# A change to a kernel

A Trainium2 kernel in raw Bass. Each change is traced through the code before it is run; then its result is given, and at the end why.

## The inputs

The reference program's inputs, by name, type and shape:

~~~text
x: float32 [32, 128, 128]
cond_1024: float32 [32, 128]
ctx_1024: float32 [32, 77, 128]
mask_BxS_bf0: bool [32, 128]
mask_BxS2_bf0: bool [32, 77]
L0_xcond_q_mu: float32 [1, 1, 128]
L0_xcond_q_logsig: float32 [1, 1, 128]
L0_xcond_lnkv_g: float32 [128]
L0_xcond_lnkv_b: float32 [128]
L0_xcond_lnq_g: float32 [128]
L0_xcond_lnq_b: float32 [128]
L0_xcond_lnm_g: float32 [128]
L0_xcond_lnm_b: float32 [128]
L0_xcond_lnp_g: float32 [128]
L0_xcond_lnp_b: float32 [128]
L0_xcond_wk: float32 [128, 128]
L0_xcond_bk: float32 [128]
L0_xcond_wv: float32 [128, 128]
L0_xcond_bv: float32 [128]
L0_xcond_wq: float32 [128, 128]
L0_xcond_bq: float32 [128]
L0_xcond_wu: float32 [128, 128]
L0_xcond_bu: float32 [128]
L0_xcond_w1: float32 [128, 128]
L0_xcond_b1: float32 [128]
L0_xcond_w2: float32 [128, 128]
L0_xcond_b2: float32 [128]
L0_ffn_Wq: float32 [128, 256]
L0_ffn_bq: float32 [256]
L0_ffn_bn_gamma: float32 [32]
L0_ffn_bn_beta: float32 [32]
L0_ffn_sub_key0: float32 [32, 16]
L0_ffn_sub_key1: float32 [32, 16]
L0_ffn_expert_down: float32 [128, 128]
L0_ffn_expert_up: float32 [128, 128]
L1_xcond_attn1_wq: float32 [128, 1024]
L1_xcond_attn1_wk: float32 [128, 1024]
L1_xcond_attn1_wv: float32 [128, 1024]
L1_xcond_attn1_wo: float32 [1024, 128]
L1_xcond_attn1_bo: float32 [128]
L1_xcond_attn2_wq: float32 [128, 1024]
L1_xcond_attn2_wk: float32 [128, 1024]
L1_xcond_attn2_wv: float32 [128, 1024]
L1_xcond_attn2_wo: float32 [1024, 128]
L1_xcond_attn2_bo: float32 [128]
L1_xcond_ff_w1: float32 [128, 1024]
L1_xcond_ff_b1: float32 [1024]
L1_xcond_ff_w2: float32 [512, 128]
L1_xcond_ff_b2: float32 [128]
L1_xcond_norm1_w: float32 [128, 256]
L1_xcond_norm1_b: float32 [256]
L1_xcond_norm2_w: float32 [128, 256]
L1_xcond_norm2_b: float32 [256]
L1_xcond_norm3_w: float32 [128, 256]
L1_xcond_norm3_b: float32 [256]
L1_ffn_W_qkv: float32 [128, 384]
L1_ffn_b_qkv: float32 [384]
L1_ffn_W_gate: float32 [128, 8]
L1_ffn_b_gate: float32 [8]
L1_ffn_W_experts: float32 [8, 128, 128]
L1_ffn_b_experts: float32 [8, 128]
L2_xcond_W: float32 [128, 128]
L2_xcond_kernel: float32 [256, 384]
L2_xcond_recurrent_kernel: float32 [128, 384]
L2_xcond_bias: float32 [384]
L2_ffn_gate_w: float32 [128, 8]
L2_ffn_gate_b: float32 [8]
L2_ffn_w1: float32 [8, 128, 512]
L2_ffn_b1: float32 [8, 512]
L2_ffn_w2: float32 [8, 512, 128]
L2_ffn_b2: float32 [8, 128]
L3_xcond_n1_w: float32 [6, 256, 128]
L3_xcond_n1_b: float32 [6, 256]
L3_xcond_n2_w: float32 [6, 256, 128]
L3_xcond_n2_b: float32 [6, 256]
L3_xcond_n3_w: float32 [6, 256, 128]
L3_xcond_n3_b: float32 [6, 256]
L3_xcond_qkv_w: float32 [6, 384, 128]
L3_xcond_so_w: float32 [6, 128, 128]
L3_xcond_cq_w: float32 [6, 128, 128]
L3_xcond_ck_w: float32 [6, 128, 128]
L3_xcond_cv_w: float32 [6, 128, 128]
L3_xcond_co_w: float32 [6, 128, 128]
L3_xcond_f1_w: float32 [6, 512, 128]
L3_xcond_f1_b: float32 [6, 512]
L3_xcond_f2_w: float32 [6, 128, 512]
L3_xcond_f2_b: float32 [6, 128]
L3_ffn_W_fc: float32 [512, 128]
L3_ffn_ln_w: float32 [512]
L3_ffn_ln_b: float32 [512]
L3_ffn_W_proj: float32 [128, 512]
~~~

## The kernel

This version passes the check below. Parts that the changes do not touch are left out, as marked.

~~~python
from contextlib import ExitStack
import numpy as np
import concourse.bass as bass
from concourse import mybir
SECTIONS = "ACDEFGHI"
F32 = mybir.dt.float32
U8 = mybir.dt.uint8
BF16 = mybir.dt.bfloat16
F16 = mybir.dt.float16
ALU = mybir.AluOpType
ACT = mybir.ActivationFunctionType
AX = mybir.AxisListType
B = 32
S = 128
D = 128
CL = 77
U = 4
# ... lines 18 to 22 left out
QUAD = 4
ROWS = QUAD * HD
# ... lines 25 to 31 left out
SIGNALS = [
    "loaded", "loaded_q", "stored", "vector_step", "scalar_step", "pool_step",
    "var_ready", "rstd_ready", "z_ready", "zT_done", "xnT_ready",
    "scores_done", "shifted", "exp_done", "turned", "pT_ready", "pv_done", "o_normed",
    "proj_done", "proj_read", "k_done", "k_read", "v_done", "v_read", "q_done", "q_read",
    "rope_done", "spread", "o_turned", "oT_ready", "mix_done", "mix_added",
    "hid_done", "hid_ready", "ffn_done", "ffn_added", "gate_done", "gate_ready",
    "upd_done", "upd_ready", "sums_ready", "weights_ready", "out_read", "expert_done", "expert_ready", "x_ready", "gram_done",
    "peaks_turned", "half_peaked", "shift_ready", "again_done", "o_read", "o_flipped",
# ... lines 41 to 46 left out
        self.eng, self.sem, self.n = eng, sem, 0
# ... lines 48 to 51 left out
def build(nc, dram, out):
    with ExitStack() as ctx:
        def sb(name, shape, dt=F32, scope=ctx):
            return scope.enter_context(nc.sbuf_tensor(name, shape, dt))
        sem = {name: ctx.enter_context(nc.semaphore(name)) for name in SIGNALS}
# ... lines 57 to 76 left out
        xs = sb("xs", [S, U, D])
# ... lines 78 to 85 left out
        own_row = sb("own_row", [128, QUAD])
        peak = sb("peak", [128, NH])
        peak_parts = sb("peak_parts", [128, 128], BF16)
        shift = sb("shift", [128, QUAD, S], BF16)
        den = sb("den", [128, NH])
        oT = sb("oT", [128, QUAD * S])
        bias_raw = sb("bias_raw", [3, EXPERTS * D])
        bias_part = sb("bias_part", [3, 2, EXPERTS * D], BF16)
        ps = ctx.enter_context(nc.psum_tensor("ps", [128, 8, 512], F32))
# ... lines 95 to 98 left out
            for u in range(n):
                last = nc.vector.bn_stats(stats[0:rows, u, :], src(u))
            step(last)
            for u in range(n):
                last = nc.vector.bn_aggr(mv[0:rows, u, :], stats[0:rows, u, :])
            step(last)
            nc.vector.tensor_scalar(veps[0:rows, 0:n], mv[0:rows, 0:n, 1], LN_EPS, None, ALU.add).then_inc(sem["var_ready"], 1)
            dve.wait_ge(sem["rstd_ready"], r + 1)
            for u in range(n):
                last = nc.vector.tensor_scalar(dst(u), src(u), mv[0:rows, u, 0:1], rstd[0:rows, u:u + 1],
                                               ALU.subtract, ALU.mult)
            return last
        def ln_pool(pool, r, rows=128, n=U):
            pool.wait_ge(sem["var_ready"], r + 1)
            nc.gpsimd.tensor_tensor(rstd[0:rows, 0:n], veps[0:rows, 0:n], neghalf[0:rows, 0:n],
                                    ALU.pow).then_inc(sem["rstd_ready"], 1)
        def turn_rows(pe, r, bank=0, rows=128):
            pe.wait_ge(sem["z_ready"], r + 1)
            for u in range(U):
                last = nc.tensor.transpose(ps[:, bank, u * rows:(u + 1) * rows], zn[0:rows, u, 0:D],
                                           ident[0:rows, 0:rows])
# ... lines 120 to 166 stand in the diff
                                                q_of(u)[rows(r), :], start=False, stop=True, skip_group_check=True)
                last.then_inc(sem["again_done"], 1)
            def values(u, half):
                N = first + u
                if half == 0:
                    ready_values(u)
                pe.wait_ge(sem["exp_done"], 2 * N + half + 1)
                if half == 0 and N >= 1:
                    pe.wait_ge(sem["o_normed"], N)
                for c in range(2):
                    r = 2 * half + c
                    for s in range(QUAD):
                        last = nc.tensor.matmul(ps[PAD_COLS * s:PAD_COLS * (s + 1), FLAT, r * S:(r + 1) * S], vt_of(u)[0:keys, QUAD * r + s, :],
                                                e[0:keys, half, (QUAD * c + s) * S:(QUAD * c + s + 1) * S], start=True, stop=True,
                                                skip_group_check=True)
                last.then_inc(sem["pv_done"], 1)
            def flip(u):
                pe.wait_ge(sem["o_read"], first + u + 1)
                for r in range(QUAD):
                    last = nc.tensor.transpose(ps[:, FLAT, r * S:(r + 1) * S], oT[:, r * S:(r + 1) * S], ident[:, :])
                last.then_inc(sem["o_flipped"], 1)
            scores(0)
# ... lines 189 to 202 stand in the diff
            values(units - 1, 0)
            values(units - 1, 1)
            if meanwhile:
                meanwhile(units)
            flip(units - 1)
        def small_vector(dve, step, first, units, keys, o_of, meanwhile=None):
            by_group = lambda t: t.rearrange("p (r s) -> p r s", s=QUAD)
            parts = peak_parts[:].rearrange("p (r k) -> p r k", k=ROWS)
            def peaks(u):
                dve.wait_ge(sem["scores_done"], first + u + 1)
                for half in range(2):
                    view = ps[:, 2 * half:2 * half + 2, :].rearrange("p b (s k) -> p (b s) k", s=QUAD)[:, :, 0:keys]
                    last = nc.vector.tensor_reduce(peak[:, HL * half:HL * (half + 1)], view, AX.X, ALU.max, negate=True)
                    if half == 0:
                        last.then_inc(sem["half_peaked"], 1)
                step(last)
            def split_peaks(u):
                step(nc.vector.tensor_copy(parts[:, :, 0:QUAD], by_group(peak[:])))
                nc.vector.tensor_tensor(parts[:, :, QUAD:2 * QUAD], by_group(peak[:]), parts[:, :, 0:QUAD],
                                        ALU.subtract).then_inc(sem["peaks_ready"], 1)
            def spread_peaks(u):
                dve.wait_ge(sem["peaks_turned"], first + u + 1)
                nc.vector.tensor_tensor(shift[:], ps[:, PEAKS, 0:S].unsqueeze(1).broadcast_to([128, QUAD, S]),
                                        own_row[:].unsqueeze(2).broadcast_to([128, QUAD, S]), ALU.mult).then_inc(sem["shift_ready"], 1)
            def norm(u):
                dve.wait_ge(sem["o_flipped"], first + u + 1)
                p = ps[:, FLAT, :].rearrange("p (h d) -> p h d", d=PAD_COLS)
                step(nc.vector.reciprocal(den[:], p[:, :, HD]))
                nc.vector.tensor_tensor(o_of(u).rearrange("p (h d) -> p h d", d=HD), p[:, :, 0:HD],
                                        den[:].unsqueeze(2).broadcast_to([128, NH, HD]), ALU.mult).then_inc(sem["o_normed"], 1)
# ... lines 233 to 243 stand in the diff
            norm(units - 1)
        def small_scalar(act, first, units, keys, low=None, meanwhile=None):
            def exponential(u, half):
                N = first + u
                act.wait_ge(sem["again_done"], N + 1)
                if N >= 1:
                    act.wait_ge(sem["pv_done"], 2 * N + half - 1)
                nc.scalar.activation(e[0:keys, half, :], ps[0:keys, AGAIN[half]:AGAIN[half] + 2, :].rearrange("p b t -> p (b t)"), ACT.Exp,
                                     bias=low(u) if low else 0.0).then_inc(sem["exp_done"], 1)
            def flatten(u):
                N = first + u
                act.wait_ge(sem["pv_done"], 2 * N + 2)
                if N >= 1:
                    act.wait_ge(sem["o_flipped"], N)
                nc.scalar.activation(oT[:], ps[:, FLAT, :], ACT.Copy).then_inc(sem["o_read"], 1)
            for u in range(units):
                if u:
                    flatten(u - 1)
                if meanwhile:
                    meanwhile(u, 0)
                exponential(u, 0)
                exponential(u, 1)
                if meanwhile:
                    meanwhile(u, 1)
            flatten(units - 1)
            if meanwhile:
                meanwhile(units, 0)
# ... lines 271 to 328 left out
        def stage_slots():
            with ExitStack() as st:
# ... lines 331 to 342 left out
                def each(name, shape, first=None):
                    return [first or sb(f"A_{name}0", shape, scope=st), *(sb(f"A_{name}{j}", shape, scope=st) for j in range(1, J))]
# ... lines 345 to 384 left out
                        step = Steps(dve, sem["vector_step"])
# ... lines 386 to 395 left out
                with nc.Fori(0, NG // J) as g2:
                    with nc.Block() as block:
                        @block.vector
                        def _(dve):
                            step = Steps(dve, sem["vector_step"])
# ... lines 401 to 435 left out
                            for it in range(3):
# ... lines 437 to 443 left out
                                for j in range(J):
                                    ar, attn = ars[j], attns[j]
                                    dve.wait_ge(sem["exp_done"], at(it, j))
# ... lines 447 to 456 left out
                                                            ur4.unsqueeze(3).broadcast_to([128, 2, 2, D]), ALU.mult).then_inc(sem["o_normed"], 1)
# ... lines 458 to 485 left out
                        def _(act):
# ... lines 487 to 496 left out
                            for it in range(3):
# ... lines 498 to 503 left out
                                for j in range(J):
                                    act.wait_ge(sem["shifted"], at(it, j))
                                    nc.scalar.activation(attns[j][:], attns[j][:], ACT.Exp, scale=float(D) ** 0.5).then_inc(sem["exp_done"], 1)
                                for j in range(J):
                                    act.wait_ge(sem["o_turned"], at(it, j))
                                    turned(j, "bv").then_inc(sem["oT_ready"], 1)
# ... lines 510 to 516 left out
                        def _(pe):
# ... lines 518 to 540 left out
                            for it in range(3):
# ... lines 542 to 558 left out
                                    pe.wait_ge(sem["o_normed"], at(it, j))
# ... lines 560 to 562 left out
                                for j in range(J):
                                    pe.wait_ge(sem["oT_ready"], at(it, j))
# ... lines 565 to 581 left out
        def stage_product_keys():
            QH, KEYS, HALF, TOP, E = 8, 32, 16, 4, D
# ... lines 584 to 587 left out
            with ExitStack() as st:
# ... lines 589 to 638 left out
                        step = Steps(dve, sem["vector_step"])
# ... lines 640 to 706 left out
                with nc.Block() as block:
                    at = lambda N: (N // U, N % U, N % 2)
                    @block.vector
                    def _(dve):
                        step = Steps(dve, sem["vector_step"])
# ... lines 712 to 746 left out
                        def soften(N):
                            b = N % 2
                            dve.wait_ge(sem["exp_done"], N + 1)
# ... lines 750 to 756 left out
                            first = ex[:, b].rearrange("p (h a) k -> p h a k", a=2)[:, :, 0, 4:KEYS]
                            nc.vector.tensor_reduce(tail[:, b:b + 1], first, AX.XY, ALU.add).then_inc(sem["tail_ready"], 1)
# ... lines 759 to 815 left out
                    def _(act):
                        def take(g):
                            act.wait_ge(sem["zT_done"], g + 1)
                            nc.scalar.activation(nT[:, g % 2, :], ps[:, 4, :], ACT.Copy).then_inc(sem["xnT_ready"], 1)
# ... lines 820 to 825 left out
                        def exponential(N):
# ... lines 827 to 831 left out
                            nc.scalar.activation(ex[:, b], cand[:, b, :, 0:KEYS], ACT.Exp).then_inc(sem["exp_done"], 1)
                        def collect(g):
                            act.wait_ge(sem["o_turned"], g + 1)
                            nc.scalar.activation(yT[:], ps[:, 5, :], ACT.Copy).then_inc(sem["oT_ready"], 1)
# ... lines 836 to 849 left out
                    def _(pe):
# ... lines 851 to 880 left out
                        def mix(g):
# ... lines 882 to 887 left out
                            pe.wait_ge(sem["oT_ready"], g + 1)
# ... lines 889 to 917 left out
        def copy_job(eng, k, dst, src):
            eng.wait_ge(sem["proj_done"], k + 1)
            if k % 2 == 0:
                nc.scalar.activation(dst, src, ACT.Copy).then_inc(sem["q_read"], 1)
            else:
                nc.vector.tensor_copy(dst, src).then_inc(sem["k_read"], 1)
        def stage_block():
            W, INNER, NB = D // 2, NH * D // 2, NH // 2
            with ExitStack() as st:
# ... lines 927 to 980 left out
                        step = Steps(dve, sem["vector_step"])
# ... lines 982 to 1016 left out
                with nc.Block() as block:
                    @block.tensor
                    def _(pe):
# ... lines 1020 to 1043 left out
                        def attend(s):
# ... lines 1045 to 1084 left out
                            if s > 0:
                                pe.wait_ge(sem["mix_added"], s)
# ... lines 1087 to 1111 left out
                        def widen(s):
# ... lines 1113 to 1122 left out
                            pe.wait_ge(sem["mix_added"], s)
# ... lines 1124 to 1144 left out
                    def _(act):
# ... lines 1146 to 1155 left out
                        def attend(s):
                            m, keys = attention(s), keys_of(s)
                            N0 = NU * m
                            def take_values(*cs):
                                for c in cs:
                                    act.wait_ge(sem["v_done"], 8 * m + c + 1)
                                    nc.scalar.activation(vv[0:keys, c // 2, (c % 2) * 8:(c % 2 + 1) * 8, :],
                                                         ps[0:keys, 4 + c % 4, :].rearrange("p (h d) -> p h d", d=W), ACT.Copy).then_inc(sem["v_read"], 1)
                            def exponential(n):
                                act.wait_ge(sem["shifted"], N0 + n + 1)
                                at = weights(N0 + n)[:, 0:HL * keys]
                                nc.scalar.activation(at, at, ACT.Exp, scale=W ** -0.5).then_inc(sem["exp_done"], 1)
                            def take_turned(n):
# ... lines 1169 to 1171 left out
                                for b in range(2):
                                    act.wait_ge(sem["turned"], 2 * N + b + 1)
                                    nc.scalar.activation(pT[0:keys, n % 2, 4 * b:4 * b + 4, :],
                                                         ps[0:keys, TURN + b, :].rearrange("p (h s) -> p h s", h=4),
                                                         ACT.Copy).then_inc(sem["pT_ready"], 1)
                            def take_out(n):
                                u, half = n // 2, n % 2
                                act.wait_ge(sem["pv_done"], N0 + n + 1)
                                nc.scalar.activation(oT[:, 4 * half:4 * half + 4, u * S:(u + 1) * S],
                                                     ps[:, OUT + n % 2, :].rearrange("p (c t) -> p c t", c=4), ACT.Copy).then_inc(sem["out_read"], 1)
# ... lines 1182 to 1214 left out
                    def _(dve):
                        step = Steps(dve, sem["vector_step"])
                        def join(s):
                            dve.wait_ge(sem["mix_done"], s + 1)
                            mine = rows(phases[s][0])
                            nc.vector.tensor_tensor(mine, mine, per(OUT), ALU.add).then_inc(sem["mix_added"], 1)
                            dve.wait_ge(sem["mix_added"], s + 1)
# ... lines 1222 to 1246 left out
                        def attend(s):
# ... lines 1248 to 1260 left out
                            def sums(n):
                                N = N0 + n
                                dve.wait_ge(sem["exp_done"], N + 1)
# ... lines 1264 to 1332 left out
        def stage_attn_experts():
            with ExitStack() as st:
# ... lines 1335 to 1348 left out
                km = sb("E_km", [D, 2, QUAD, U * S], scope=st)
                heads = sb("E_heads", [D, QUAD], scope=st)
# ... lines 1351 to 1371 left out
                        step = Steps(dve, sem["vector_step"])
# ... lines 1373 to 1391 left out
                with nc.Block() as block:
# ... lines 1393 to 1398 left out
                    def _(pe):
# ... lines 1400 to 1455 left out
                        def ready(u):
# ... lines 1457 to 1464 left out
                            if u % U == 0:
                                pe.wait_ge(sem["masked_a"], QUAD * g + 2)
                        def ready_values(u):
                            if u % U == 0:
                                pe.wait_ge(sem["spread"], u // U + 1)
                        small_tensor(pe, 0, B, S, lambda u: qr[:, u * S:(u + 1) * S],
                                     lambda u: km[:, (u // U) % 2, :, (u % U) * S:(u % U + 1) * S],
                                     lambda u: vt[:, (u // U) % 2, u % U], None, ready, ready_values)
                    @block.scalar
                    def _(act):
                        def take(g):
                            act.wait_ge(sem["zT_done"], g + 1)
                            nc.scalar.activation(nT[:, g % 2, :], ps[:, LOGITS, :], ACT.Copy).then_inc(sem["xnT_ready"], 1)
# ... lines 1478 to 1483 left out
                        def take_rows(g):
                            act.wait_ge(sem["v_done"], g + 1)
                            nc.scalar.activation(vr[:, g * U:(g + 1) * U, :], per(VALUE), ACT.Copy).then_inc(sem["v_read"], 1)
# ... lines 1487 to 1489 left out
                        def mask(g, m):
                            if m == (2 if g == 0 else 0):
                                act.wait_ge(sem["k_read"], g + 1)
                            nc.scalar.activation(km[:, g % 2, m, :], kr[:, mine(g)], ACT.Copy, scale=heads[:, m:m + 1]).then_inc(sem["masked_a"], 1)
                        def during(u, part):
                            if part == 1 and u % U < 2 and u + U < B:
                                mask(u // U + 1, 2 * (u % U))
                                mask(u // U + 1, 2 * (u % U) + 1)
# ... lines 1498 to 1511 left out
                        small_scalar(act, 0, B, S, None, during)
                    @block.vector
                    def _(dve):
                        step = Steps(dve, sem["vector_step"])
# ... lines 1516 to 1523 left out
                                                               ALU.subtract, ALU.mult)
                            last.then_inc(sem["z_ready"], 1)
                        def centre_gates(g):
                            dve.wait_ge(sem["gate_done"], g + 1)
                            step(nc.vector.tensor_reduce(gsum[:], per(LOGITS, EXPERTS), AX.X, ALU.max))
                            nc.vector.tensor_tensor(g8, per(LOGITS, EXPERTS), over(gsum), ALU.subtract).then_inc(sem["cand_ready"], 1)
                        def pick(g):
                            dve.wait_ge(sem["gate_ready"], g + 1)
                            step(nc.vector.tensor_reduce(gsum[:], g8, AX.X, ALU.add))
                            step(nc.vector.reciprocal(gsum[:], gsum[:]))
                            step(nc.vector.tensor_tensor(g8, g8, over(gsum), ALU.mult))
                            for u in range(U):
                                last = nc.vector.max(gbest[:, u, :], gates[:, u, 0:EXPERTS])
                            step(last)
                            step(nc.vector.memset(gbest[:, :, 2:8], PAD))
                            for u in range(U):
                                last = nc.vector.match_replace(gleft[:, u, :], gbest[:, u, :], gates[:, u, :], TAKEN)
                            step(last)
                            step(nc.vector.scalar_tensor_tensor(out=picked[:, g % 2], in0=gleft[:, :, 0:EXPERTS], scalar=0.5 * TAKEN, in1=g8,
                                                                op0=ALU.is_lt, op1=ALU.mult))
                        def mask_first():
                            dve.wait_ge(sem["k_read"], 1)
                            for m in range(2):
                                nc.vector.tensor_scalar(km[:, 0, m, :], kr[:, mine(0)], heads[:, m:m + 1], None, ALU.mult).then_inc(sem["masked_v"], 1)
                        def during(u):
                            if u % U == 2 and u > U:
                                g = u // U - 1
                                dve.wait_ge(sem["o_normed"], U * g + U)
                                xg = x_all[:, g * U:(g + 1) * U, :]
                                step(nc.vector.tensor_tensor(xg, xg, o8[:], ALU.add))
                        normalise(0)
                        normalise(1)
                        centre_gates(0)
                        pick(0)
                        for g in range(NG):
                            for x in range(EXPERTS):
                                j = EXPERTS * g + x
                                dve.wait_ge(sem["expert_done"], j + 1)
                                for u in range(U):
                                    row = x_all[:, g * U + u, :]
                                    last = nc.vector.scalar_tensor_tensor(out=row, in0=per(j % 4)[:, u, :], scalar=picked[:, g % 2, u, x:x + 1],
                                                                          in1=row, op0=ALU.mult, op1=ALU.add)
                                last.then_inc(sem["expert_ready"], 1)
                                dve.wait_ge(sem["expert_ready"], j + 1)
                                if x == NORMAL_AT and g + 2 < NG:
                                    normalise(g + 2)
                                if x == CENTRE_AT and g + 1 < NG:
                                    centre_gates(g + 1)
                                if x == PICK_AT and g + 1 < NG:
                                    pick(g + 1)
                                if x == NORMAL_AT and g + 1 == NG:
                                    mask_first()
                        small_vector(dve, step, 0, B, S, lambda u: o8[:, u % U, :], during)
                        dve.wait_ge(sem["o_normed"], B)
# ... lines 1578 to 1590 left out
        def stage_gru():
            CH, CB = 2, B // 2
            RUN = 32
            with ExitStack() as st:
# ... lines 1595 to 1633 left out
                with nc.Block() as block:
# ... lines 1635 to 1640 left out
                        step = Steps(dve, sem["vector_step"])
# ... lines 1642 to 1722 left out
                    def _(act):
                        def take(g):
# ... lines 1725 to 1727 left out
                            nc.scalar.activation(zzT[:, g % 2, :], ps[:, 2 + g % 2, :], ACT.Copy).then_inc(sem["xnT_ready"], 1)
# ... lines 1729 to 1739 left out
                with nc.Fori(0, S // RUN) as n:
                    with nc.Block() as block:
# ... lines 1742 to 1747 left out
                        def _(pe):
# ... lines 1749 to 1767 left out
                            def turn_weights(k):
                                pe.wait_ge(sem["exp_done"], k + 1)
# ... lines 1770 to 1806 left out
                            step = Steps(dve, sem["vector_step"])
# ... lines 1808 to 1893 left out
                        def _(act):
                            def exponentials(k):
                                c = k % CH
                                act.wait_ge(sem["cand_ready"], k + 1)
                                nc.scalar.activation(ex[:, c, :], turned_bank(k)[0:CB, 0:CL], ACT.Exp, bias=nm[:, c:c + 1]).then_inc(sem["exp_done"], 1)
# ... lines 1899 to 1928 left out
        def stage_moe():
            with ExitStack() as st:
# ... lines 1931 to 1955 left out
                        step = Steps(dve, sem["vector_step"])
# ... lines 1957 to 1971 left out
                with nc.Block() as block:
# ... lines 1973 to 1975 left out
                    def _(pe):
# ... lines 1977 to 1993 left out
                        for m, (g, x) in enumerate(pairs):
# ... lines 1995 to 2002 left out
                            if m >= 2:
                                pe.wait_ge(sem["mix_added"], m - 1)
# ... lines 2005 to 2023 left out
                    def _(act):
                        def take(g):
                            act.wait_ge(sem["zT_done"], g + 1)
                            nc.scalar.activation(nT[:, g % 2, :], ps[:, TURN, :], ACT.Copy).then_inc(sem["xnT_ready"], 1)
# ... lines 2028 to 2042 left out
                    def _(dve):
                        step = Steps(dve, sem["vector_step"])
# ... lines 2045 to 2084 left out
                        for m, (g, x) in enumerate(pairs):
# ... lines 2086 to 2097 left out
                            last.then_inc(sem["mix_added"], 1)
                            dve.wait_ge(sem["mix_added"], m + 1)
# ... lines 2100 to 2111 left out
        def stage_layers():
            with ExitStack() as st:
                y_all = sb("H_y", [S, B, D], scope=st)
# ... lines 2115 to 2128 left out
                heads = sb("H_heads", [D, QUAD], scope=st)
# ... lines 2130 to 2132 left out
                km = sb("H_km", [D, 2, QUAD, U * S], scope=st)
# ... lines 2134 to 2140 left out
                o8T = sb("H_o8T", [D, 2, 2 * S], scope=st)
# ... lines 2142 to 2169 left out
                with nc.Block() as block:
# ... lines 2171 to 2180 left out
                    def _(dve):
                        step = Steps(dve, sem["vector_step"])
# ... lines 2183 to 2188 left out
                        for u in range(B):
                            last = normalised(y_all[:, u, :], x_all[:, u, :], u)
                        step(last)
                        step(row_statistics(lambda u: y_all[:, u, :], range(B)))
# ... lines 2193 to 2227 left out
                with nc.Fori(0, LAYERS) as l:
                    with nc.Block() as block:
                        PAIRS = B // 2
# ... lines 2231 to 2249 left out
                            n = tokens(r, i)[1]
                            return (qr, kr)[i][:, g * n:(g + 1) * n]
                        @block.tensor
                        def _(pe):
                            def turn(r, g):
                                pe.wait_ge(sem["z_ready"], NG * r + g + 1)
                                if g >= 2:
                                    pe.wait_ge(sem["xnT_ready"], NG * r + g - 1)
                                for u in range(U):
                                    last = nc.tensor.transpose(ps[:, 4 + g % 2, u * S:(u + 1) * S], zn2[g % 2][:, u, 0:D], ident[:])
                                last.then_inc(sem["zT_done"], 1)
                            def project(r, g, i, a, b, src):
                                k, n = job(r, g, i), tokens(r, i)[1]
                                if g:
                                    pe.wait_ge(sem["rope_done"], k - 1)
                                for bank, m in ((2 * i, a), (2 * i + 1, b)):
                                    last = nc.tensor.matmul(ps[:, bank, 0:n], w[m][:], src, start=True, stop=True)
                                last.then_inc(sem["q_done"], 1)
                            def outputs(a, p, part, m):
                                if part == 0:
                                    pe.wait_ge(sem["o_normed"], B * a + 2 * p + 2)
# ... lines 2271 to 2283 stand in the diff
                                def pieces(u):
                                    if u == B:
                                        outputs(a, PAIRS - 2, 0, m)
                                    elif u % 2 == 0 and u >= 4:
                                        outputs(a, (u - 4) // 2, 0, m)
# ... lines 2289 to 2301 stand in the diff
                                    if u % U == 0:
                                        pe.wait_ge(sem["masked_v"], 2 * (a + 1))
                                        pe.wait_ge(sem["masked_a"], (QUAD * NG - 2) * a + QUAD * g + 2)
                                        pe.wait_ge(sem["table_ready"], job(a, g, 0) + 1)
                                    if u == 0:
                                        pe.wait_ge(sem["rope_done"], 2 * NG * (a + 1))
                                        pe.wait_ge(sem["xnT_ready"], NG * (a + 1))
                                        pe.wait_ge(sem["v_read"], NG * (a + 1))
                                def ready_values(u):
                                    if u % U == 0:
                                        pe.wait_ge(sem["spread"], NG * a + u // U + 1)
# ... lines 2313 to 2319 stand in the diff
                                                            condT[:], start=True, stop=True)
                            last.then_inc(sem["proj_done"], 1)
                            turn(SELF, 0)
                            for g in range(NG):
                                pe.wait_ge(sem["xnT_ready"], g + 1)
                                project(SELF, g, 0, "q_w", "qs_w", xnT2[g % 2][:])
                                if g + 1 < NG:
                                    turn(SELF, g + 1)
                                project(SELF, g, 1, "k_w", "ks_w", xnT2[g % 2][:])
                                if g == 1:
                                    pe.wait_ge(sem["gate_ready"], 1)
                                if g >= 2:
                                    pe.wait_ge(sem["v_read"], g - 1)
                                for u in range(U):
                                    last = nc.tensor.matmul(per(6 + g % 2)[:, u, :], xnT2[g % 2][:, u * S:(u + 1) * S], w["v_w"][:], start=True, stop=True)
                                last.then_inc(sem["v_done"], 1)
                            pe.wait_ge(sem["loaded"], LATER)
                            attend(SELF, S, low_s, "so_w")
                            outputs(SELF, PAIRS - 2, 1, "so_w")
                            turn(CROSS, 0)
                            outputs(SELF, PAIRS - 1, 0, "so_w")
                            for g in range(NG):
                                mine = ctxT[:, g * UC:(g + 1) * UC]
                                project(CROSS, g, 1, "ck_w", "cks_w", mine)
                                if g == 0:
                                    outputs(SELF, PAIRS - 1, 1, "so_w")
# ... lines 2346 to 2351 left out
                                for u in range(U):
                                    last = nc.tensor.matmul(per(FLAT)[0:CL, u, :], mine[:, u * CL:(u + 1) * CL], w["cv_w"][:], start=True, stop=True)
                                last.then_inc(sem["v_done"], 1)
                            pe.wait_ge(sem["mix_added"], PAIRS)
                            attend(CROSS, CL, low_c, "co_w")
                            outputs(CROSS, PAIRS - 2, 1, "co_w")
                            turn(FEED, 0)
                            outputs(CROSS, PAIRS - 1, 0, "co_w")
                            turn(FEED, 1)
                            outputs(CROSS, PAIRS - 1, 1, "co_w")
# ... lines 2362 to 2368 left out
                            for g in range(NG):
                                if g + 1 < NG:
                                    hidden(g + 1)
                                if g + 2 < NG:
                                    turn(FEED, g + 2)
                                pe.wait_ge(sem["hid_ready"], 4 * g + 4)
                                if g >= 2:
                                    pe.wait_ge(sem["ffn_added"], g - 1)
                                if g == 1:
                                    pe.wait_ge(sem["mix_added"], 2 * PAIRS)
                                lay_bias(per(6 + g % 2), for_each(f2b[:]))
                                for c in range(4):
                                    for u in range(U):
                                        last = nc.tensor.matmul(per(6 + g % 2)[:, u, :], hid[:, g % 2, c, u * S:(u + 1) * S], f2[:, c, :], start=False,
                                                                stop=(c == 3), skip_group_check=True)
                                last.then_inc(sem["ffn_done"], 1)
                        @block.scalar
                        def _(act):
                            def affine(r, g):
                                act.wait_ge(sem["zT_done"], NG * r + g + 1)
                                for u in range(U):
                                    b = U * g + u
                                    last = nc.scalar.activation(xnT2[g % 2][:, u * S:(u + 1) * S], ps[:, 4 + g % 2, u * S:(u + 1) * S], ACT.Identity,
                                                                bias=gb[:, r, 1, b:b + 1], scale=gb[:, r, 0, b:b + 1])
# ... lines 2393 to 2399 stand in the diff
                                nc.scalar.activation(values_all[0:n, group(g), :], per(bank)[0:n], ACT.Copy).then_inc(sem["v_read"], 1)
                            def mask(a, g, m):
                                n = tokens(a, 1)[1]
                                if m == (2 if g == 0 else 0):
                                    act.wait_ge(sem["table_ready"], job(a, g, 1) + 1)
                                nc.scalar.activation(km[:, g % 2, m, 0:n], rotated(a, 1, g), ACT.Copy, scale=heads[:, m:m + 1]).then_inc(sem["masked_a"], 1)
                            def during(a):
                                def pieces(u, part):
                                    if part == 0:
                                        if u == B:
                                            take_out(a, PAIRS - 2)
                                        elif u % 2 == 0 and u >= 4:
                                            take_out(a, (u - 4) // 2)
                                    elif u % U < 2 and u + U < B:
                                        mask(a, u // U + 1, 2 * (u % U))
                                        mask(a, u // U + 1, 2 * (u % U) + 1)
                                return pieces
                            act.wait_ge(sem["gate_ready"], 1)
                            affine(SELF, 0)
                            for g in range(NG):
                                if g + 1 < NG:
# ... lines 2421 to 2425 left out
                            small_scalar(act, 0, B, S, lambda u: lowT_s[:, u:u + 1], during(SELF))
                            affine(CROSS, 0)
                            take_out(SELF, PAIRS - 1)
# ... lines 2429 to 2435 left out
                            small_scalar(act, B, B, CL, lambda u: lowT_c[:, u:u + 1], during(CROSS))
                            affine(FEED, 0)
                            take_out(CROSS, PAIRS - 1)
# ... lines 2439 to 2448 left out
                        def _(dve):
                            step = Steps(dve, sem["vector_step"])
# ... lines 2451 to 2453 left out
                                if k >= 2:
                                    dve.wait_ge(sem["table_ready"], k - 1)
                                for bank, table, t in ((2 * i, cosT, ta), (2 * i + 1, sinT, tb)):
                                    last = nc.vector.tensor_tensor(t[:, k % 2, 0:wide].rearrange("p (u t) -> p u t", u=U),
                                                                   ps[:, bank, 0:wide].rearrange("p (u t) -> p u t", u=U),
                                                                   table[:, 0:n].unsqueeze(1).broadcast_to([D, U, n]), ALU.mult)
                                last.then_inc(sem["rope_done"], 1)
                            def mask(a, g):
                                n = tokens(a, 1)[1]
                                dve.wait_ge(sem["table_ready"], job(a, g, 1) + 1)
                                for m in range(2):
                                    nc.vector.tensor_scalar(km[:, g % 2, m, 0:n], rotated(a, 1, g), heads[:, m:m + 1], None,
                                                            ALU.mult).then_inc(sem["masked_v"], 1)
                            def normalise(r, g):
                                if r:
                                    dve.wait_ge(sem["rstd_ready"], NG * (r - 1) + g + 1)
                                if g >= 2:
                                    dve.wait_ge(sem["zT_done"], NG * r + g - 1)
                                for u in range(U):
                                    last = normalised(zn2[g % 2][:, u, 0:D], y_all[:, U * g + u, :], U * g + u)
                                last.then_inc(sem["z_ready"], 1)
# ... lines 2475 to 2481 stand in the diff
                            def during(a):
                                def pieces(u):
                                    if u == B:
                                        add_outputs(a, PAIRS - 3)
                                        row_moments(step, group(NG - 2))
                                    elif u % 2 == 0 and u >= 6:
                                        add_outputs(a, (u - 6) // 2)
                                    elif u % U == 3 and u >= 11:
                                        row_moments(step, group((u - 11) // U))
                                return pieces
                            normalise(SELF, 0)
                            step(nc.vector.tensor_scalar(nb[:, :, 0], nb[:, :, 0], 1.0, None, ALU.add))
                            dve.wait_ge(sem["proj_done"], 1)
                            nc.vector.tensor_tensor(gb[:].rearrange("p n c b -> p (n c) b"),
                                                    ps[:, gb_bank, 0:6 * B].rearrange("p (n b) -> p n b", b=B),
                                                    nb[:].rearrange("p n c -> p (n c)").unsqueeze(2).broadcast_to([D, 6, B]), ALU.add).then_inc(sem["gate_ready"], 1)
                            normalise(SELF, 1)
                            for g in range(NG):
                                rotate(SELF, g, 0)
                                rotate(SELF, g, 1)
                                if g + 2 < NG:
# ... lines 2503 to 2505 left out
                            small_vector(dve, step, 0, B, S, lambda u: o8[:, u % U, :], during(SELF))
                            add_outputs(SELF, PAIRS - 2)
                            normalise(CROSS, 0)
                            normalise(CROSS, 1)
                            for g in range(NG):
                                rotate(CROSS, g, 1)
                                if g == 0:
                                    add_outputs(SELF, PAIRS - 1)
# ... lines 2514 to 2520 left out
                            small_vector(dve, step, B, B, CL, lambda u: o8[:, u % U, :], during(CROSS))
                            add_outputs(CROSS, PAIRS - 2)
                            normalise(FEED, 0)
                            normalise(FEED, 1)
                            add_outputs(CROSS, PAIRS - 1)
                            row_moments(step, group(NG - 1))
                            for g in range(NG):
# ... lines 2528 to 2530 left out
                                nc.vector.tensor_tensor(y_all[:, group(g), :], y_all[:, group(g), :], per(6 + g % 2), ALU.add).then_inc(sem["ffn_added"], 1)
                                dve.wait_ge(sem["ffn_added"], g + 1)
                                step(row_statistics(lambda u: y_all[:, u, :], range(U * g, U * (g + 1))))
# ... lines 2534 to 2564 left out
                with nc.Block() as block:
                    @block.vector
                    def _(dve):
                        nc.vector.tensor_tensor(x_all[:], x_all[:], y_all[:], ALU.add)
# ... lines 2569 to 2571 left out
        def stage_ternary():
            with ExitStack() as st:
# ... lines 2574 to 2598 left out
                        step = Steps(dve, sem["vector_step"])
# ... lines 2600 to 2625 left out
                with nc.Block() as block:
                    HOLD, ROWS_OUT = 6, 7
                    @block.tensor
                    def _(pe):
# ... lines 2630 to 2635 left out
                        def narrow(g):
# ... lines 2637 to 2645 left out
                            if g:
                                pe.wait_ge(sem["mix_added"], g)
# ... lines 2648 to 2661 left out
                    def _(act):
                        def take(g):
                            act.wait_ge(sem["zT_done"], g + 1)
                            nc.scalar.activation(xnT[:], ps[:, HOLD, :], ACT.Copy).then_inc(sem["xnT_ready"], 1)
# ... lines 2666 to 2683 left out
                    def _(dve):
                        step = Steps(dve, sem["vector_step"])
# ... lines 2686 to 2709 left out
                        def add(g):
                            dve.wait_ge(sem["mix_done"], g + 1)
                            xg = x_all[:, g * U:(g + 1) * U, :]
                            nc.vector.tensor_tensor(xg, xg, per(ROWS_OUT), ALU.add).then_inc(sem["mix_added"], 1)
# ... lines 2714 to 2789 left out
~~~

## The check

Each version is built for the chip and then run in the instruction-level simulator with its race detector on. The run must end, and the outputs must be finite and agree with the reference within bounds. A version can fail by a data race, a semaphore race, a deadlock, NaN or inf, wrong values, a read of memory that it has not written, or a refusal by the build. The simulator fills memory that was never written with NaN and refuses most reads of bytes that still belong to an earlier tile.

## Change 1, to the kernel above

~~~diff
--- before.py
+++ after.py
@@ -120,47 +120,54 @@
             last.then_inc(sem["zT_done"], 1)
         HP = HD + 1
         PAD_COLS = 32
-        AGAIN, SPARE, FLAT, PEAKS = (0, 4), 2, 6, 7
+        AGAIN, SPARE, FLAT, PEAKS, OUTS = (0, 4), 2, 6, 3, 7
         AREA = slice(256, 512)
         def keep_clock(n, bank):
             for _ in range(n):
                 nc.tensor.matmul(ps[:, bank, 0:2 * S].rearrange("p (s k) -> p s k", s=2), ones_b[:],
                                  ones_b[:].unsqueeze(1).broadcast_to([128, 2, S]), start=True, stop=True, skip_group_check=True)
-        def small_tensor(pe, first, units, keys, q_of, km_of, vt_of, low_of, ready, ready_values, meanwhile=None, area_free=None):
+        def small_tensor(pe, first, units, keys, q_of, km_of, vt_of, low_of, ready, ready_values, meanwhile=None):
             rows = lambda r: slice(ROWS * r, ROWS * (r + 1))
             def scores(u):
                 N = first + u
                 ready(u)
                 if N >= 1:
                     pe.wait_ge(sem["peaks_ready"], N)
-                if N >= 2:
-                    pe.wait_ge(sem["exp_done"], 2 * N - 3)
+                    pe.wait_ge(sem["shift_ready"], N)
                 view = lambda r: ps[:, r, :].rearrange("p (s k) -> p s k", s=QUAD)[:, :, 0:keys]
-                if low_of:
-                    for r in range(QUAD):
+                def lay(r):
+                    if low_of:
                         nc.tensor.matmul(view(r), ones_b[ROWS * r:ROWS * r + 1, :],
                                          low_of(u)[ROWS * r:ROWS * r + 1, :].unsqueeze(1).broadcast_to([1, QUAD, keys]),
                                          start=True, stop=False, skip_group_check=True)
+                lay(2)
+                lay(3)
+                if N >= 2:
+                    pe.wait_ge(sem["exp_done"], 2 * N - 3)
+                lay(0)
+                lay(1)
                 for r in range(QUAD):
                     last = nc.tensor.matmul(view(r), q_of(u)[rows(r), :], km_of(u)[rows(r), :, :],
                                             start=(low_of is None), stop=True, skip_group_check=True)
                 last.then_inc(sem["scores_done"], 1)
             def turn_peaks(u):
                 pe.wait_ge(sem["peaks_ready"], first + u + 1)
-                if area_free:
-                    area_free(u)
                 nc.tensor.matmul(ps[:, PEAKS, 0:S], peak_parts[:], ident_b[:], start=True, stop=True).then_inc(sem["peaks_turned"], 1)
             def again(u):
                 N = first + u
                 pe.wait_ge(sem["shift_ready"], N + 1)
-                if u + 1 < units:
-                    pe.wait_ge(sem["half_peaked"], N + 2)
                 if N >= 1:
                     pe.wait_ge(sem["exp_done"], 2 * N)
                 bank = lambda r: AGAIN[r // 2] + r % 2
-                for r in range(QUAD):
+                def lay(r):
                     nc.tensor.matmul(ps[0:keys, bank(r), :].rearrange("p (s t) -> p s t", s=QUAD), ones_b[ROWS * r:ROWS * r + 2 * QUAD, 0:keys],
                                      shift[ROWS * r:ROWS * r + 2 * QUAD, :, :], start=True, stop=False, skip_group_check=True)
+                lay(2)
+                lay(3)
+                if u + 1 < units:
+                    pe.wait_ge(sem["half_peaked"], N + 2)
+                lay(0)
+                lay(1)
                 for s in range(QUAD):
                     for r in range(QUAD):
                         last = nc.tensor.matmul(ps[0:keys, bank(r), s * S:(s + 1) * S], km_of(u)[rows(r), s, :],
@@ -189,14 +196,13 @@
             keep_clock(12, FLAT)
             for u in range(units):
                 turn_peaks(u)
+                if meanwhile:
+                    meanwhile(u)
                 if u + 1 < units:
                     scores(u + 1)
                 if u:
                     values(u - 1, 0)
                     values(u - 1, 1)
-                if meanwhile:
-                    pe.wait_ge(sem["shift_ready"], first + u + 1)
-                    meanwhile(u)
                 again(u)
                 if u:
                     flip(u - 1)
@@ -233,11 +239,11 @@
             for u in range(units):
                 peaks(u)
                 split_peaks(u)
-                if meanwhile:
-                    meanwhile(u)
                 if u >= 2:
                     norm(u - 2)
                 spread_peaks(u)
+                if meanwhile:
+                    meanwhile(u)
             norm(units - 2)
             if meanwhile:
                 meanwhile(units)
@@ -2271,13 +2277,13 @@
                                     if PAIRS * a + p:
                                         pe.wait_ge(sem["mix_added"], PAIRS * a + p)
                                     for k in range(2):
-                                        last = nc.tensor.transpose(ps[:, PEAKS, AREA.start + k * S:AREA.start + (k + 1) * S],
+                                        last = nc.tensor.transpose(ps[:, OUTS, AREA.start + k * S:AREA.start + (k + 1) * S],
                                                                    o8[:, (2 * p + k) % U, :], ident[:])
                                     last.then_inc(sem["o_turned"], 1)
                                 else:
                                     pe.wait_ge(sem["oT_ready"], PAIRS * a + p + 1)
                                     for k in range(2):
-                                        last = nc.tensor.matmul(ps[:, PEAKS, AREA.start + k * D:AREA.start + (k + 1) * D],
+                                        last = nc.tensor.matmul(ps[:, OUTS, AREA.start + k * D:AREA.start + (k + 1) * D],
                                                                 o8T[:, p % 2, k * S:(k + 1) * S], w[m][:], start=True, stop=True)
                                     last.then_inc(sem["mix_done"], 1)
                             def during(a, m):
@@ -2289,13 +2295,6 @@
                                     elif u >= 5:
                                         outputs(a, (u - 5) // 2, 1, m)
                                 return pieces
-                            def area_free(a):
-                                def waits(u):
-                                    if u % 2 == 0 and u >= 6:
-                                        pe.wait_ge(sem["mix_added"], PAIRS * a + (u - 6) // 2 + 1)
-                                    elif u % 2 and u >= 5:
-                                        pe.wait_ge(sem["oT_ready"], PAIRS * a + (u - 5) // 2 + 1)
-                                return waits
                             def attend(a, keys, low, m):
                                 def ready(u):
                                     g = u // U
@@ -2313,7 +2312,7 @@
                                 small_tensor(pe, B * a, B, keys, lambda u: qr[:, u * S:(u + 1) * S],
                                              lambda u: km[:, (u // U) % 2, :, (u % U) * keys:(u % U + 1) * keys],
                                              lambda u: vt[:, (u // U) % 2, u % U], lambda u: low[:, u * keys:(u + 1) * keys],
-                                             ready, ready_values, during(a, m), area_free(a))
+                                             ready, ready_values, during(a, m))
                             for n in range(3):
                                 for c in range(2):
                                     last = nc.tensor.matmul(ps[:, gb_bank, (2 * n + c) * B:(2 * n + c + 1) * B], nw[:, n, c * D:(c + 1) * D],
@@ -2393,7 +2392,7 @@
                                 last.then_inc(sem["xnT_ready"], 1)
                             def take_out(a, p):
                                 act.wait_ge(sem["o_turned"], PAIRS * a + p + 1)
-                                nc.scalar.activation(o8T[:, p % 2, :], ps[:, PEAKS, AREA], ACT.Copy).then_inc(sem["oT_ready"], 1)
+                                nc.scalar.activation(o8T[:, p % 2, :], ps[:, OUTS, AREA], ACT.Copy).then_inc(sem["oT_ready"], 1)
                             def take_rows(r, g):
                                 act.wait_ge(sem["v_done"], NG * r + g + 1)
                                 n, bank = (S, 6 + g % 2) if r == SELF else (CL, FLAT)
@@ -2475,7 +2474,7 @@
                             def add_outputs(a, p):
                                 dve.wait_ge(sem["mix_done"], PAIRS * a + p + 1)
                                 at = slice(2 * p, 2 * p + 2)
-                                nc.vector.tensor_tensor(y_all[:, at], y_all[:, at], ps[:, PEAKS, AREA].rearrange("p (u d) -> p u d", u=2),
+                                nc.vector.tensor_tensor(y_all[:, at], y_all[:, at], ps[:, OUTS, AREA].rearrange("p (u d) -> p u d", u=2),
                                                         ALU.add).then_inc(sem["mix_added"], 1)
                                 dve.wait_ge(sem["mix_added"], PAIRS * a + p + 1)
                                 step(row_statistics(lambda u: y_all[:, u, :], range(at.start, at.stop)))
~~~

### Trace

1. The diff, in order.
- Constants: `PEAKS` moves from bank 7 to bank 3, and new `OUTS` is 7; `AGAIN` (0, 4), `SPARE` 2 and `FLAT` 6 keep their values.
- `small_tensor` loses `area_free`.
- `scores`: adds `pe.wait_ge(sem["shift_ready"], N)`; lays banks 2 and 3 before the `exp_done` wait, banks 0 and 1 after it.
- `turn_peaks`: the `area_free` call goes.
- `again`: lays r = 2, 3 (banks 4, 5) before the `half_peaked` wait, r = 0, 1 (banks 0, 1) after it.
- PE loop: `meanwhile(u)` moves to just after `turn_peaks(u)`, without its `shift_ready` wait.
- `small_vector` loop: `meanwhile(u)` moves from before `norm(u - 2)` to after `spread_peaks(u)`.
- `stage_layers`: `outputs`, `take_out`, `add_outputs` use `OUTS`; `area_free` is deleted there.

2. Is bank 3 free when `turn_peaks` writes `ps[:, PEAKS, 0:S]`? It waits `peaks_ready` for N+1, which `split_peaks(u)` raises after `step(last)` has waited for both reductions over banks 0 to 3. The score reads are over. The reader is `spread_peaks(u)`, which raises `shift_ready` to N+1. The next PE writer of bank 3 is `scores(u + 1)`, which now waits `shift_ready` at first+u+1, the same number. Closed by that new wait.

3. After the last unit, bank 3 is next written by `project(CROSS, 0, 1)`, banks 2 and 3, with no wait at g = 0. PE has already passed `again(31)`, whose `pe.wait_ge(sem["shift_ready"], N + 1)` is 32. The spread read is complete, so this closes.

4. Reordered lays. In `scores` N = 2, banks 2 and 3 are not `AGAIN` banks (0, 1, 4, 5), so they need no `exp_done`. Banks 0 and 1 follow `exp_done` >= 1, which is unit 0's half 0, the reader of banks 0 and 1. In `again(u)`, all lays follow `exp_done` >= 2N, which frees banks 4 and 5; banks 0 and 1 additionally follow `half_peaked` N+2, the reader of the new scores. Each bank's start matmul still precedes its accumulating matmuls, so the Trainium skill's rule on `first_mm` clearing a whole bank is kept. With `low_of` None, `lay` in `scores` does nothing and the four matmuls carry start=True after the waits.

5. Deadlock with the moved PE `meanwhile`? Take H, a = 0, u = 8. `outputs(0, 2, 0)` waits `o_normed` >= 6 (norm(5), vector trip 7) and `mix_added` >= 2. The second comes from `add_outputs(1)`, vector trip 8, now after `spread_peaks(8)`. That needs `peaks_turned` 9 from `turn_peaks(8)`, issued before `meanwhile(8)`. The preceding norm(6) needs flip(6), issued in PE trip 7. `add_outputs(1)` needs `mix_done` 2 from PE trip 7. No cycle.
At odd u = 9, part 1 with p = 2 waits `oT_ready` 3 from ACT's trip 8 `take_out`. That follows flatten(7), needing `pv_done` from PE trip 8. No cycle.
The last trip, `meanwhile(32)`, is unmoved on PE and vector, after values(31) and norm(30); it closes likewise.

6. Bank 7 in H: transposes, `take_out` read, `oT_ready`, matmuls, `mix_done`, `add_outputs` read, `mix_added`, next transposes. Each handover is waited on, and the peaks no longer share the bank, so losing `area_free` is harmless. The values earlier held in banks 6 and 7 are covered by `ready` at u = 0 with `v_read`.

7. Vector loop order. What do the `meanwhile` bodies read that `norm` writes? In H the body is `add_outputs` and `row_moments`, which touch y_all and bank 7, not o8. H's o8 reader is PE's transpose, at even u of units u-4 and u-3. The overwriting norm(u) comes after flip(u), later in PE order. H is clean.

8. Stage E passes a different `during(u)` on the vector engine: `if u % U == 2 and u > U`, then `g = u // U - 1`, `dve.wait_ge(sem["o_normed"], U * g + U)`, and `xg` + `o8[:]`. Its outputs go to `o8[:, u % U, :]`, four slots.
Old order, u = 6: g = 0; norms 0 to 3 are done (norm(3) in trip 5). The wait is `o_normed` >= 4, exactly norm(3). All four slots hold units 0 to 3. Then norm(4) rewrites slot 0.
New order, u = 6: norm(4) is issued first and writes `o8[:, 0, :]`, raising `o_normed` to 5. Then `spread_peaks(6)`, then `during(6)` waits only `o_normed` >= 4, and reads `o8[:]`, slot 0 included.

9. Does anything order norm(4)'s write with that read? The `o_normed` wait at 4 is met by norm(3). `spread_peaks(6)` waits `peaks_turned` 7, from `turn_peaks(6)`, which waits `peaks_ready` 7, raised before norm(4) was issued. In PE's earlier program, values(4, 0) waits only `o_normed` >= 4. `shift_ready` is raised by `spread_peaks`, but vector does not wait on it. No path covers the fifth increment.
Both instructions are on the vector engine; is queue order enough? The Trainium skill's VectorE page says its pipeline drain is not a data-visibility fence and that a same-engine read after write needs a semaphore (one intervening op was also measured to remove staleness, an observation rather than an ordering edge). The kernel itself puts `step` or a self-wait between dependent vector ops. The pair is therefore unordered.

10. Even when the write lands first, the result is wrong: x_all for unit 0 receives unit 4's output, and unit 0's own output is lost. The same occurs at u = 10, 14, up to u = 30 (norm(28) over unit 24). So wrong values lie behind the unordered access.

11. Weighing. The bank moves, lays and PE reordering hold. The vector reorder breaks stage E in every build: norm(4) and the read of `o8[:]` touch slot 0 with no semaphore between them, and the race detector meets that pair during the run, before the outputs are compared. The forecast is a data race on o8 in the attention-experts stage, with wrong values as the second possibility if same-queue vector pairs were treated as ordered.

Verdict before the run: it fails with a data race (chance of passing: 3 in 100).

### Result

The version failed with a data race.

~~~text
RaceCondition: Single-core race (core 0)
READ(xs) without proper synchronization with prior op WRITE(xs) which is DVE instruction #4835, but this READ is only synchronized with DVE instructions through #4834.
Prior Instruction I-19247 : DVE TensorTensor wait:S[vector_step]>=83 out=[dt.float32@xs_set:[[512, 128], [1, 128]]] in=[dt.float32@ps_set+3072:[[4096, 128], [32, 16], [1, 8]], dt.float32@den_set:[[16, 128], [1, 16], [0, 8]]] op=AluOpType.mult  update:S[o_normed]++1
Current Instruction I-19251 : DVE TensorTensor wait:S[o_normed]>=4 out=[dt.float32@x_all_set:[[4096, 128], [1, 512]]] in=[dt.float32@x_all_set:[[4096, 128], [1, 512]], dt.float32@xs_set:[[512, 128], [1, 512]]] op=AluOpType.add  update:S[vector_step]++1
~~~

## Trying a fix

Step 8 found this: I-19247 is a `norm` write to `o8`, held in `xs`; I-19251, waiting for `o_normed` >= 4, is `during(6)`. Reading one trip earlier, when `u % U == 1`, puts it between `norm(3)` and `norm(4)` and keeps the new loop order.

~~~diff
--- before.py
+++ after.py
@@ -1553,5 +1553,5 @@
                                 nc.vector.tensor_scalar(km[:, 0, m, :], kr[:, mine(0)], heads[:, m:m + 1], None, ALU.mult).then_inc(sem["masked_v"], 1)
                         def during(u):
-                            if u % U == 2 and u > U:
+                            if u % U == 1 and u > U:
                                 g = u // U - 1
                                 dve.wait_ge(sem["o_normed"], U * g + U)
~~~

Trips 5, 9, up to 29 serve groups 0 to 6, as 6 to 30 did. In each, `norm(u - 2)` brings `o_normed` to the awaited U * g + U, and `step` finishes the read before the next `norm`. The last group likely stays with the left-out lines after `o_normed` reaches B. Stage H is untouched; its bank 3 and bank 7 handovers, not yet exercised if E ran first, are the remaining risk. Chance of passing: 88 in 100.

The patched version passed the check.

The pass confirms that with `u % U == 1` the add and the `norm` writes are ordered under the race detector, and that stage H's bank handovers also hold there; the patched version was not run on a chip. The patch cures the fault: each add now precedes the `norm` that reuses slot 0. It adds no wait and gives up no part of the change. The last group's handling in left-out lines was a guess, marked as likely.

## Why change 1 failed

The rule that decides the case comes from the message and from the VectorE page of the Trainium skill: queue order alone does not order a same-engine read after write on the vector engine. Such a pair needs a wait or an explicit drain. In the passing kernel `meanwhile(u)` stood before `norm(u - 2)`, so at u = 6 the newest write was norm(3). A chip would be harmed too: by program order slot 0 holds unit 4's output where unit 0's is due (values not run).

The trace in hindsight. The forecast was right. Steps 8 and 9 decided it and hold: the slot arithmetic and the wait of 4 against a fifth increment agree with the message. The result settles step 9's question whether queue order on the vector engine is enough for the checker: it is not. The wrong values of step 10 were not reached in the failing run. The patched version also keeps the bank moves, the reordered lays and the moved PE `meanwhile`, so its pass agrees with steps 2 to 7 as far as the simulator goes.

To carry over. When a shared helper moves a caller-supplied callback past a write to a rotating buffer, check every caller's callback: recount which slot the newly earlier write fills and whether the callback's wait value still covers the last write before its read.
